# A change to a kernel

A Trainium2 kernel in raw Bass. Each change is traced through the code before it is run; then its result is given, and at the end why.

## The inputs

The reference program's inputs, by name, type and shape:

~~~text
L0_attn_hidden_states: float32 [1, 1024, 256]
L0_attn_ln1_w: float32 [256]
L0_attn_W_in: float32 [256, 770]
L0_attn_conv_w: float32 [4, 512]
L0_attn_conv_b: float32 [512]
L0_attn_dt_bias: float32 [2]
L0_attn_A_log: float32 [2]
L0_attn_D: float32 [2]
L0_attn_norm_w: float32 [256]
L0_attn_W_out: float32 [256, 256]
L0_attn_ln2_w: float32 [256]
L0_attn_w1: float32 [256, 1024]
L0_attn_w3: float32 [256, 1024]
L0_attn_w2: float32 [1024, 256]
L0_ffn_factors: float32 [8, 256, 256]
L0_ffn_bias: float32 [256]
L1_attn_W_Q: float32 [32, 256, 64]
L1_attn_W_K: float32 [8, 256, 64]
L1_attn_W_V: float32 [8, 256, 64]
L1_attn_W_O: float32 [8, 64, 256]
L1_ffn_gate_w: float32 [8, 256]
L1_ffn_w1: float32 [8, 704, 256]
L1_ffn_w3: float32 [8, 704, 256]
L1_ffn_w2: float32 [8, 256, 704]
~~~

## The kernel

This version passes the check below. Parts that the changes do not touch are left out, as marked.

~~~python
from contextlib import ExitStack
import numpy as np
import concourse.bass as bass
from concourse import mybir
F32 = mybir.dt.float32
F32R = mybir.dt.float32r
BF16 = mybir.dt.bfloat16
I32 = mybir.dt.int32
U32 = mybir.dt.uint32
ALU = mybir.AluOpType
ACT = mybir.ActivationFunctionType
AX_X = mybir.AxisListType.X
P = 128
T = 1024
TT = T // P
D = 256
KD = D // P
GT = 4
GROUPS = TT // GT
GW = GT * P
# ... lines 21 to 28 left out
HEADS = 8
DH = 64
QH = 32 // HEADS
QKV = HEADS * DH
QB = QKV // P
E = 8
I = 704
IH = I // 2
IB = (I + P - 1) // P
ILAST = I - (IB - 1) * P
TOP = 2
TILES_MAX = TOP * T // P + E - 1
SLOT_TILES = E * TT + 1
SLOT_W = D + 4
# ... lines 43 to 48 left out
def build(nc, x_in, small_in, const_in, w_in, w_out, f_w13, f_w2, factors, ffn_bias, wq, wk, wv, wo,
          gate, m_w1, m_w3, m_w2, m_w2t, out):
    slots_in = nc.dram_tensor("expert_in", [SLOT_TILES * P, SLOT_W], F32, kind="Internal").ap()
    with ExitStack() as ctx:
        def sb(name, cols, dt=F32):
            return ctx.enter_context(nc.sbuf_tensor(name, [P, cols], dt))
        def sem(name):
            return ctx.enter_context(nc.semaphore(name))
        def view(tensor, start, *dims):
            n = int(np.prod(dims))
            a = tensor[:, start:start + n]
            if len(dims) == 2:
                return a.rearrange("p (a b) -> p a b", a=dims[0])
# ... lines 62 to 68 stand in the diff
        fac_sb = view(early, at, RANK, KD * D); at += RANK * KD * D
        wq_sb = view(early, at, QH, KD * QKV); at += QH * KD * QKV
        zs = view(early, at, KD, T); kv_at = at; at += KD * T
        yg = view(early, at, KD, T); at += KD * T
        xpad = view(early, at, CONV_BLOCKS, T + TAPS - 1); ffn_a = [view(early, at, FB, GW)]
        at += CONV_BLOCKS * (T + TAPS - 1)
        cv = view(early, at, CONV_BLOCKS, T); ffn_a.append(view(early, at, FB, GW))
        at += CONV_BLOCKS * T
        assert at <= 2 * E * KD * I
        mixed_w = view(early, KD * N_IN, KD, D)
        wq_sum = view(early, KD * N_IN + RANK * KD * D, KD, QKV)
        wk_sb = view(early, kv_at, KD, QKV)
        wv_sb = view(early, kv_at + KD * QKV, KD, QKV)
        ew1 = view(early, 0, E, KD * I)
        ew3 = view(early, E * KD * I, E, KD * I)
        at = 0
        fw13 = view(mid, at, 2, KD, FF); at += 2 * KD * FF
        fw2 = view(mid, at, FB, D); at += FB * D
        wout_sb = view(mid, at, KD, D); at += KD * D
        tok = view(mid, at, 2, 2 * P); at += 4 * P
        ddx = view(mid, at, 2, H_SSD * P); at += 4 * P
        ramp = view(mid, at, 2, H_SSD * P); at += 4 * P
        decays = view(mid, at, 2, 4 * P); at += 8 * P
        mt = view(mid, at, 2, H_SSD * P); at += 4 * P
        ce = view(mid, at, 2, H_SSD * P); at += 4 * P
        sq = view(mid, at, 2, H_SSD * P); at += 4 * P
# ... lines 95 to 101 stand in the diff
        zT = view(work, 5120, QB, P)
        wo_sb = view(work, 6144, QB, D)
        sgate = [view(work, 0, GW), view(work, GW, GW)]
        at = 0
        xs = view(work, at, 2, SLOT_W); at += 2 * SLOT_W
        eg = view(work, at, 2, IH); at += I
        ea = view(work, at, 2, I); at += 2 * I
        eaT = view(work, at, 2, IB, P); at += 2 * IB * P
        ey = view(work, at, 2, D); at += 2 * D
        assert at <= 7 * 1024
        cst = sb("cst", N_CONST)
        ident, le_m, gt_m, lt_m, ones = (cst[:, c:c + P] for c in (C_IDENT, C_LE, C_GT, C_LT, C_ONES))
# ... lines 114 to 122 left out
        veps = sb("veps", TT); rstd = sb("rstd", TT)
        veps2 = sb("veps2", TT); rstd2 = sb("rstd2", TT)
        mhalf = sb("mhalf", TT)
# ... lines 126 to 137 left out
        onehot = view(rt_t, 3 * TT * E, TT, TOP, E)
        slot_e = view(rt_t, 5 * TT * E, TT, TOP, E)
        rank_e = view(rt_t, 7 * TT * E, TT, E)
        base_e = view(dts_t, 0, TT + 1, E)
        rs_t = sb("rs", 12 * TT)
        rs = [rs_t[:, i * TT:(i + 1) * TT] for i in range(12)]
        top_f = view(rs_t, 8 * TT, TT, TOP)
        slot_f = view(rs_t, 10 * TT, TT, TOP)
        top_i_t = sb("top_i", TT * 8, U32); top_i = view(top_i_t, 0, TT, 8)
        slot_i_t = sb("slot_i", TOP * TT, U32); slot_i = view(slot_i_t, 0, TT, TOP)
        ecmp = view(bias_sb, 0, 24, E)
        eid_f = bias_sb[:, 216:240]
        eid = sb("eid", 24, I32)
        region = sb("region", 24, I32)
        dest = top_i_t[:, 0:24]
# ... lines 153 to 158 stand in the diff
            xn = view(xn_t, 0, TT, D)
# ... lines 160 to 166 stand in the diff
        split_w = [[view(split_t, (w * 2 + part) * KD * I, KD, I) for part in range(2)] for w in range(2)]
        xsT_t = sb("xsT", 4 * D, F32R)
        xsT = [[view(xsT_t, (2 * part + b) * D, KD, P) for b in range(2)] for part in range(2)]
        ps = ctx.enter_context(nc.psum_tensor("ps", [P, 8, 512], F32))
        s_x = [sem(f"x_loaded{g}") for g in range(GROUPS)]
        s_ident = sem("identity_loaded")
        s_small, s_const, s_win, s_mixw, s_ffnw = (sem(n) for n in (
            "small_loaded", "const_loaded", "win_loaded", "wout_loaded", "ffnw_loaded"))
        s_fac, s_wq, s_kv, s_wo, s_gate = (sem(n) for n in (
            "factors_loaded", "wq_loaded", "kv_loaded", "wo_loaded", "gate_loaded"))
        s_e13, s_e2 = sem("expert_w13_loaded"), sem("expert_w2_loaded")
        s_pad, s_padded = sem("pad_set"), sem("slots_padded")
        s_cbf = sem("bf16_constants")
        s_pool0 = sem("pool_constants")
        s_var, s_rstd, s_hh, s_tr, s_hT = (sem(n) for n in (
            "variance", "rstd", "normalised", "transposed", "feature_major"))
        s_var2, s_rstd2 = sem("variance2"), sem("rstd2")
        s_proj, s_evac, s_conv, s_xbc = (sem(n) for n in ("in_proj", "in_evac", "conv_tap", "conv_silu"))
        s_dtp, s_dtv, s_dta = sem("dt_proj"), sem("dt_vector"), sem("dt_scalar")
        s_decp, s_dec, s_dd = sem("decay_sum"), sem("decay_exp"), sem("decay_dt")
        s_ramp, s_front_tr, s_front_seg, s_front_g = (sem(n) for n in (
            "ramp", "chunk_transposed", "segments", "bc_product"))
        s_tok, s_exp, s_mt, s_ce, s_ddx = (sem(n) for n in ("chunk_tokens", "decays", "mt", "ce", "ddx"))
        s_y, s_st, s_state, s_yg, s_sq, s_ss = (sem(n) for n in (
            "y_sum", "state_sum", "state", "y_gated", "y_squared", "square_sum"))
        s_yv, s_yr = sem("y_variance"), sem("y_rstd")
        s_wn = sem("wout_scaled")
        s_mo, s_r2 = sem("mixer_out"), sem("mixer_residual")
        s_xr = sem("x_plus_residual")
        s_gu, s_sg, s_fa, s_fo, s_x1 = (sem(n) for n in (
            "ffn_gate_up", "ffn_silu", "ffn_act", "ffn_out", "x1"))
# ... lines 198 to 203 stand in the diff
        s_zT, s_ao, s_x3 = sem("zT"), sem("attn_out"), sem("x3")
        s_rT, s_rTc, s_lg, s_lmax, s_lexp, s_chosen, s_cnt = (sem(n) for n in (
            "routed_transposed", "routed_T", "logits", "logit_max", "logit_exp", "chosen", "counts"))
        s_slots, s_scat, s_table, s_dest = sem("slots"), sem("scattered"), sem("tile_table"), sem("destinations")
        s_now, s_idle = sem("slot_tails_ready"), sem("pool_waited")
        s_xs = [sem(f"slot_tile_loaded{b}") for b in range(2)]
        s_ext, s_exT, s_eg, s_eu, s_esg, s_ea = (sem(n) for n in (
            "slot_tile_transposed", "slot_tile_T", "expert_gate", "expert_up", "expert_silu", "expert_act"))
        s_eat, s_eaa, s_ead, s_ey, s_eyc = (sem(n) for n in (
            "act_transposed", "act_T_scalar", "act_T_vector", "expert_y", "expert_y_copied"))
        s_eys = sem("expert_y_scattered")
        s_xhi = sem("slot_tile_hi")
        s_whi = [sem(f"expert_w{w}_hi") for w in (1, 3)]
# ... lines 217 to 229 stand in the diff
                                                                            for fb in range(2)]
        LAST = TILES_MAX - 1
        @block.sync
        def _(sp):
            xv = x_in.rearrange("(t p) d -> p t d", p=P)
            for g in range(GROUPS):
                sp.dma_start(x[:, g * GT:(g + 1) * GT, :], xv[:, g * GT:(g + 1) * GT, :]).then_inc(s_x[g], 16)
            sp.dma_start(win_sb, w_in.rearrange("(k p) n -> p k n", p=P)).then_inc(s_win, 16)
            sp.dma_start(wout_sb, w_out.rearrange("(k p) n -> p k n", p=P)).then_inc(s_mixw, 16)
            sp.dma_start(fac_sb, factors).then_inc(s_fac, 16)
            sp.dma_start(wq_sb, wq).then_inc(s_wq, 16)
            sp.dma_start(fw13, f_w13).then_inc(s_ffnw, 16)
            sp.dma_start(fw2, f_w2.rearrange("(f p) n -> p f n", p=P)).then_inc(s_ffnw, 16)
            sp.dma_start(bias_sb[:, :], ffn_bias).then_inc(s_gate, 16)
            sp.dma_start(gate_sb, gate).then_inc(s_gate, 16)
            sp.wait_ge(s_pad, 1)
            for e in range(E):
                sp.dma_start(slots_in[e * T:(e + 1) * T, :].rearrange("(t p) w -> p t w", p=P),
                             pad[:, :].unsqueeze(1).broadcast_to([P, TT, SLOT_W])).then_inc(s_padded, 16)
            sp.dma_start(slots_in[E * T:, :], pad[:, :]).then_inc(s_padded, 16)
            sp.wait_ge(s_r2, TT)
            sp.dma_start(wk_sb, wk).then_inc(s_kv, 16)
# ... lines 252 to 273 stand in the diff
                tile = nc.sync.value_load(region[0:1, bass.ds(i, 1)], min_val=0, max_val=SLOT_TILES - 1)
                sp.dma_start(xs[:, b], slots_in[bass.ts(tile, P), :]).then_inc(s_xs[b], 16)
            sp.wait_ge(s_table, 1)
# ... lines 277 to 282 stand in the diff
                    sp.wait_ge(s_dest, 2 * j + b + 1)
                    load_slots(2 * j + b + 2, b)
            sp.wait_ge(s_ext, LAST - 1)
            sp.wait_ge(s_dest, LAST - 1)
            load_slots(LAST, 0)
            sp.wait_ge(s_eys, 16 * TILES_MAX)
        @block.gpsimd
        def _(pool):
            n_pool = [0]
            def link(ins):
                n_pool[0] += 1
                ins.then_inc(s_pool, 1)
                pool.wait_ge(s_pool, n_pool[0])
            nc.gpsimd.memset(mhalf[:, :], -0.5).then_inc(s_pool0, 1)
# ... lines 297 to 305 left out
            def rstds(ph, g):
                pool.wait_ge(s_var, GROUPS * ph + g + 1)
                c = slice(g * GT, (g + 1) * GT)
                nc.gpsimd.tensor_tensor(rstd[:, c], veps[:, c], mhalf[:, c], ALU.pow).then_inc(s_rstd, 1)
                if ph == PH_MIX:
                    pool.wait_ge(s_var2, g + 1)
                    nc.gpsimd.tensor_tensor(rstd2[:, c], veps2[:, c], mhalf[:, c],
                                            ALU.pow).then_inc(s_rstd2, 1)
            for g in range(GROUPS):
# ... lines 315 to 344 left out
            nc.gpsimd.tensor_tensor(rstd2[:, :], veps2[:, :], mhalf[:, :], ALU.pow).then_inc(s_yr, 1)
            for g in range(GROUPS):
# ... lines 347 to 350 left out
            pool.wait_ge(s_wq, 16)
            for r in range(1, QH):
                ins = nc.gpsimd.tensor_tensor(wq_sb[:, 0], wq_sb[:, 0], wq_sb[:, r], ALU.add)
                if r < QH - 1:
                    link(ins)
            ins.then_inc(s_wqsum, 1)
            pool.wait_ge(s_gate, 32)
            for g in range(GROUPS):
                rstds(PH_FAC, g)
                for t in range(g * GT, (g + 1) * GT):
                    pool.wait_ge(s_hh, TT * PH_FAC + t + 1)
# ... lines 362 to 377 stand in the diff
                    pool.wait_ge(s_eys, 16 * i)
                    pool.wait_ge(s_idle, i)
                nc.gpsimd.tensor_tensor(rstd2[:, 0:1], mhalf[:, 0:1], mhalf[:, 0:1], ALU.mult).then_inc(s_idle, 1)
                nc.gpsimd.indirect_dma_start(
                    out=out, out_offset=bass.IndirectOffsetOnAxis(ap=dest_now[:, b:b + 1], axis=0),
                    in_=ey[:, b], in_offset=None, compute_op=ALU.add).then_inc(s_eys, 16)
            pool.wait_ge(s_out, (TT + 1) * 16)
            return_rows(0, 0, first=True)
            return_rows(1, 1)
            with pool.Fori(1, LAST // 2) as j:
                for b in range(2):
# ... lines 389 to 391 left out
        def _(act):
# ... lines 393 to 397 left out
            def feature_major(ph, g, scale_col=None):
                act.wait_ge(s_tr, GROUPS * ph + g + 1)
                for k in range(KD):
                    dst = hT[:, k, g * GW:(g + 1) * GW]
                    if scale_col is None:
                        last = nc.scalar.copy(dst, ps[:, k, :])
                    else:
                        last = nc.scalar.activation(dst, ps[:, k, :], ACT.Copy,
                                                    scale=small[:, scale_col + k:scale_col + k + 1])
# ... lines 407 to 414 left out
            def projected(q):
# ... lines 416 to 418 left out
                if fb < 2:
                    last = nc.scalar.activation(zs[:, fb, g * GW:(g + 1) * GW], bank, ACT.Silu)
                else:
                    c = fb - 2
                    nc.scalar.copy(xpad[:, c, TAPS - 1 + g * GW:TAPS - 1 + (g + 1) * GW], bank)
                    last = nc.scalar.activation(
                        cv[:, c, g * GW:(g + 1) * GW], bank, ACT.Identity,
                        scale=small[:, C_CONVW + 4 * c + 3:C_CONVW + 4 * c + 4],
                        bias=small[:, C_CONVB + c:C_CONVB + c + 1])
                last.then_inc(s_evac, 1)
            def convolved(g):
                for c in range(CONV_BLOCKS):
                    act.wait_ge(s_conv, g * 12 + 8 + c + 1)
                    a = cv[:, c, g * GW:(g + 1) * GW]
# ... lines 433 to 454 left out
            for c in range(TT):
# ... lines 456 to 459 left out
                nc.scalar.copy(tok[:, b], ps[:, 0, 0:2 * P]).then_inc(s_tok, 1)
                act.wait_ge(s_front_seg, c + 1)
                nc.scalar.activation(decays[:, b], ps[:, 2, :], ACT.Exp).then_inc(s_exp, 1)
                if c >= 1:
                    squares(c - 1)
            squares(TT - 1)
            feature_major(PH_FFN, 0, C_LN2)
            for q in range(GROUPS * FB):
                if q == FB:
                    feature_major(PH_FFN, 1, C_LN2)
                act.wait_ge(s_gu, q + 1)
                if q >= 2:
                    act.wait_ge(s_fa, q - 1)
                nc.scalar.activation(sgate[q % 2], ps[:, 2 + q % 2, :], ACT.Silu).then_inc(s_sg, 1)
# ... lines 474 to 485 stand in the diff
                act.wait_ge(s_max, u + 1)
                if u >= 4:
                    act.wait_ge(s_pt, u - 3)
                src = ps[:, 2 * (u % 2):2 * (u % 2) + 2, :].rearrange("p a b -> p (a b)")[:, 0:w]
                nc.scalar.activation(probs[u % 4][:, 0:w], src, ACT.Exp, bias=nmax[:, u:u + 1],
                                     accum_out=psums[:, u:u + 1]).then_inc(s_pr, 1)
            def probs_feature_major(u):
                w = (u // HEADS + 1) * P
                act.wait_ge(s_pt, u + 1)
                if u >= 4:
                    act.wait_ge(s_pv, u // 2 - 1)
                nc.scalar.copy(pT[u % 4][:, 0:w],
                               ps[:, 4:6, :].rearrange("p a b -> p (a b)")[:, 0:w]).then_inc(s_pT, 1)
            def z_feature_major(i):
                act.wait_ge(s_pv, (i + 1) * HEADS // 2)
                if i >= 1:
                    act.wait_ge(s_ao, i)
                nc.scalar.copy(zT.rearrange("p a b -> p (a b)"), ps[:, 6 + i % 2, :]).then_inc(s_zT, 1)
            def routed_feature_major(i):
# ... lines 505 to 507 left out
                nc.scalar.copy(routed_T[:, i % 2], ps[:, 6 + i % 2, 0:D]).then_inc(s_rTc, 1)
# ... lines 509 to 527 left out
            def expert_aT(i, b):
                act.wait_ge(s_eat, i + 1)
                nc.scalar.copy(eaT[:, b, 0:4, :].rearrange("p a b -> p (a b)"), ps[:, 4, :]).then_inc(s_eaa, 1)
            def expert_y(i, b, first=False):
# ... lines 532 to 535 left out
                nc.scalar.activation(ey[:, b], ps[:, 6, 0:D], ACT.Copy, scale=w_now[:, b:b + 1]).then_inc(s_eyc, 1)
            def weights_hi(e, w):
                nc.scalar.copy(split_w[w][0].rearrange("p k n -> p (k n)").unsqueeze(1),
                               (ew1, ew3)[w][:, bass.ds(e, 1), :]).then_inc(s_whi[w], 1)
            def expert_of(i):
                return nc.scalar.value_load(eid[0:1, bass.ds(i, 1)], min_val=0, max_val=E - 1)
            def slot_tile_hi(i, b):
                act.wait_ge(s_ext, i + 1)
                nc.scalar.copy(xsT[0][b], ps[:, 7, 0:D].rearrange("p (k t) -> p k t", k=KD)).then_inc(s_xhi, 1)
            def next_weights(i, first=False):
# ... lines 546 to 553 left out
                nc.scalar.copy(idle_act[:, 0:1], mhalf[:, 0:1])
                weights_hi(e, 1)
            act.wait_ge(s_table, 1)
            act.wait_ge(s_e13, 2 * E * 16)
            act.wait_ge(s_out, (TT + 1) * 16)
            act.wait_ge(s_lg, TT)
            nc.scalar.copy(idle_act[:, 1:2], mhalf[:, 0:1])
# ... lines 561 to 583 left out
        def _(dve):
# ... lines 585 to 590 left out
            def variances(ph, src, g):
                for t in range(g * GT, (g + 1) * GT):
                    if ph == PH_FFN:
                        dve.wait_ge(s_r2, t + 1)
                    elif ph == PH_FAC:
                        dve.wait_ge(s_x1, t + 1)
                    elif ph == PH_ATT:
# ... lines 598 to 603 left out
                c = slice(g * GT, (g + 1) * GT)
                if ph == PH_FFN:
                    link(V.tensor_tensor(veps2[:, c], mv[:, c, 0], mv[:, c, 0], ALU.mult))
                    V.scalar_tensor_tensor(veps[:, c], mv[:, c, 1], EPS, veps2[:, c], ALU.add,
                                           ALU.add).then_inc(s_var, 1)
                else:
                    V.tensor_scalar(veps[:, c], mv[:, c, 1], EPS, None, ALU.add).then_inc(s_var, 1)
            def normalise(ph, src, g):
                dve.wait_ge(s_rstd, GROUPS * ph + g + 1)
                for t in range(g * GT, (g + 1) * GT):
                    if ph > 0:
                        dve.wait_ge(s_tr, GROUPS * (ph - 1) + g + 1)
                    if ph == PH_FFN:
                        V.tensor_scalar(hh[:, t, :], src[:, t, :], rstd[:, t:t + 1], None,
                                        ALU.mult).then_inc(s_hh, 1)
                    else:
                        V.tensor_scalar(hh[:, t, :], src[:, t, :], mv[:, t, 0:1], rstd[:, t:t + 1],
                                        ALU.subtract, ALU.mult).then_inc(s_hh, 1)
            for g in range(GROUPS):
                dve.wait_ge(s_x[g], 16)
                variances(PH_MIX, x, g)
            for g in range(GROUPS):
                c = slice(g * GT, (g + 1) * GT)
                dve.wait_ge(s_rstd, g + 1)
                link(V.tensor_tensor(veps2[:, c], rstd[:, c], rstd[:, c], ALU.mult))
                link(V.tensor_tensor(veps2[:, c], veps2[:, c], mv[:, c, 1], ALU.mult))
                V.tensor_scalar(veps2[:, c], veps2[:, c], EPS, None, ALU.add).then_inc(s_var2, 1)
            for g in range(GROUPS):
                c = slice(g * GT, (g + 1) * GT)
                dve.wait_ge(s_rstd2, g + 1)
                link(V.tensor_tensor(rstd2[:, c], rstd2[:, c], rstd[:, c], ALU.mult))
                for t in range(g * GT, (g + 1) * GT):
                    V.tensor_scalar(hh[:, t, :], x[:, t, :], mv[:, t, 0:1], rstd2[:, t:t + 1],
                                    ALU.subtract, ALU.mult).then_inc(s_hh, 1)
            for t in range(TT):
                V.tensor_scalar(xn[:, t, :], x[:, t, :], mv[:, t, 0:1], rstd[:, t:t + 1],
                                ALU.subtract, ALU.mult)
# ... lines 641 to 657 left out
            def convolve(g):
                dve.wait_ge(s_evac, (g + 1) * CONV_BLOCKS)
                for k in range(TAPS - 1):
                    for c in range(CONV_BLOCKS):
                        if k:
                            dve.wait_ge(s_conv, (g * (TAPS - 1) + k - 1) * CONV_BLOCKS + c + 1)
                        a = cv[:, c, g * GW:(g + 1) * GW]
                        V.scalar_tensor_tensor(a, xpad[:, c, k + g * GW:k + (g + 1) * GW],
# ... lines 666 to 745 left out
            normalise(PH_FFN, xn, 1)
            swiglu(0)
            residual(0, s_fo, s_xr, s_x1)
            variances(PH_FAC, x, 0)
            normalise(PH_FAC, x, 0)
            swiglu(1)
            residual(1, s_fo, s_xr, s_x1)
            variances(PH_FAC, x, 1)
            normalise(PH_FAC, x, 1)
            residual(0, s_mx, s_xb, s_x2)
            variances(PH_ATT, x, 0)
            normalise(PH_ATT, x, 0)
# ... lines 758 to 767 stand in the diff
                src = ps[:, 2 * (u % 2):2 * (u % 2) + 2, :].rearrange("p a b -> p (a b)")[:, 0:w]
                V.tensor_reduce(nmax[:, u:u + 1], src, AX_X, ALU.max, negate=True).then_inc(s_max, 1)
            def normalised(u):
                w = (u // HEADS + 1) * P
                dve.wait_ge(s_pr, u + 1)
                V.reciprocal(pinv[:, u:u + 1], psums[:, u:u + 1]).then_inc(s_pinv, 1)
                dve.wait_ge(s_pinv, u + 1)
                V.tensor_scalar(probs[u % 4][:, 0:w], probs[u % 4][:, 0:w], pinv[:, u:u + 1], None,
                                ALU.mult).then_inc(s_pn, 1)
            def add_attention(i):
                dve.wait_ge(s_ao, i + 1)
                V.tensor_tensor(x[:, i, :], x[:, i, :], ps[:, 6 + i % 2, 0:D], ALU.add).then_inc(s_x3, 1)
            iota_e = iota[:, 0:E].unsqueeze(1).broadcast_to([P, TOP, E])
            def route_variance(t):
# ... lines 782 to 784 left out
                V.tensor_scalar(veps[:, t:t + 1], mv[:, t, 1:2], EPS, None, ALU.add).then_inc(s_var, 1)
            def route_normalise(t):
                dve.wait_ge(s_rstd, GROUPS * PH_MOE + t + 1)
                V.tensor_scalar(hh[:, t, :], x[:, t, :], mv[:, t, 0:1], rstd[:, t:t + 1],
                                ALU.subtract, ALU.mult).then_inc(s_hh, 1)
# ... lines 790 to 793 left out
            def route_choice(t):
# ... lines 795 to 799 left out
                link(V.tensor_copy(top_f[:, t, :], top_i[:, t, 0:TOP]))
                link(V.tensor_tensor(onehot[:, t], iota_e, top_f[:, t, :].unsqueeze(2).broadcast_to([P, TOP, E]),
# ... lines 802 to 804 left out
                V.tensor_copy(slot_rows[:, t, D:D + 1], cst[:, C_TOKEN + t:C_TOKEN + t + 1])
                V.tensor_copy(slot_rows[:, t, D + 1:D + 2], top_f[:, t, 0:1])
                link(V.tensor_tensor(rs[3][:, t:t + 1], top_v[:, t, 0:1], top_v[:, t, 1:2], ALU.add))
                link(V.reciprocal(rs[4][:, t:t + 1], rs[3][:, t:t + 1]))
                V.tensor_scalar(slot_rows[:, t, D + 2:], top_v[:, t, 0:TOP], rs[4][:, t:t + 1], None, ALU.mult)
            def route_slots(t):
# ... lines 811 to 815 left out
                link(V.tensor_tensor(slot_e[:, t], onehot[:, t],
                                     rank_e[:, t, :].unsqueeze(1).broadcast_to([P, TOP, E]), ALU.mult))
                link(V.tensor_reduce(slot_f[:, t, :], slot_e[:, t], AX_X, ALU.add))
                V.tensor_copy(slot_i[:, t, :], slot_f[:, t, :]).then_inc(s_slots, 1)
            link(V.tensor_scalar(base_e[:, 0, :], iota[:, 0:E], float(T), None, ALU.mult))
# ... lines 821 to 837 left out
            link(V.scalar_tensor_tensor(rs[9], iota[:, 0:E], -float(T), base_e[:, TT, :], ALU.mult, ALU.add))
# ... lines 839 to 848 left out
            link(V.scalar_tensor_tensor(first_tile, eid_f, float(TT), first_tile, ALU.mult, ALU.subtract))
# ... lines 850 to 857 left out
            def expert_xT(i, b):
                dve.wait_ge(s_xhi, i + 1)
                V.tensor_tensor(xsT[1][b], ps[:, 7, 0:D].rearrange("p (k t) -> p k t", k=KD), xsT[0][b].bitcast(F32),
                                ALU.subtract).then_inc(s_exT, 1)
                now = bass.ds(i, 1)
# ... lines 863 to 867 left out
            def weights_lo(i, w, e):
                dve.wait_ge(s_whi[w], i + 1)
                hi, lo = (a.rearrange("p k n -> p (k n)").unsqueeze(1) for a in split_w[w])
                V.tensor_tensor(lo, (ew1, ew3)[w][:, bass.ds(e, 1), :], hi.bitcast(F32),
                                ALU.subtract).then_inc(s_wlo[w], 1)
            def expert_of(i):
                return nc.vector.value_load(eid[0:1, bass.ds(i, 1)], min_val=0, max_val=E - 1)
            def slot_tails(i, b, first=False):
# ... lines 876 to 878 left out
                now = bass.ds(i, 1)
                V.tensor_copy(dest_now[:, b:b + 1], dest[:, now])
                V.tensor_tensor(w_now[:, b:b + 1], w_first[:, now], w_second[:, now], ALU.add).then_inc(s_now, 1)
            def expert_aT(i, b):
                dve.wait_ge(s_eat, i + 1)
                V.tensor_copy(eaT[:, b, 4, :], ps[:, 5, 0:P])
                V.tensor_copy(eaT[0:ILAST, b, 5, :], ps[0:ILAST, 5, P:2 * P]).then_inc(s_ead, 1)
# ... lines 886 to 915 left out
        def _(pe):
            mm = nc.tensor.matmul
            def transposes(ph, g):
                if ph or g:
                    pe.wait_ge(s_hT, GROUPS * ph + g)
# ... lines 921 to 931 left out
            for q, (g, fb) in enumerate(IN_FILLS):
                if q < 2 * CONV_BLOCKS and q % CONV_BLOCKS == 0:
                    pe.wait_ge(s_hT, g + 1)
                if q == CONV_BLOCKS:
                    for t in range(TT):
                        for k in range(KD):
                            last = mm(ps[:, 6, 64 + H_SSD * t:64 + H_SSD * (t + 1)], hT[:, k, t * P:(t + 1) * P],
# ... lines 939 to 942 left out
                for k in range(KD):
                    last = mm(ps[:, 2 + q % 4, :], win_sb[:, k, fb * P:(fb + 1) * P],
                              hT[:, k, g * GW:(g + 1) * GW], start=(k == 0), stop=(k == KD - 1))
# ... lines 946 to 948 left out
            mm(ps[:, 6, 0:16], gt_m, da, start=True, stop=True)
            mm(ps[:, 6, 16:32], ones, da, start=True, stop=True).then_inc(s_decp, 1)
            def front(c):
                cols = slice(c * P, (c + 1) * P)
# ... lines 953 to 959 left out
                for k in range(2):
                    last = nc.tensor.transpose(ps[:, 0, k * P:(k + 1) * P], cv[:, k, cols], ident)
# ... lines 962 to 966 left out
                mm(ps[:, 2, 0:2 * P], gt_m, rmp, start=True, stop=False)
                mm(ps[:, 2, 0:2 * P], ident_b[:, :], neg_s[:, :], start=False, stop=True)
                mm(ps[:, 2, 2 * P:4 * P], ones, rmp, start=True, stop=True).then_inc(s_front_seg, 1)
                if c >= 1:
                    pe.wait_ge(s_mt, c)
                mm(ps[:, 1, 0:2 * P], cv[:, 1, cols], cv[:, 2:4, cols], start=True, stop=True).then_inc(s_front_g, 1)
            def back(c):
# ... lines 974 to 976 left out
                if c < TT - 1:
                    pe.wait_ge(s_ddx, c + 1)
                    mm(ps[:, 5, 0:2 * P], tok[:, b, P:2 * P], ddx[:, b], start=True, stop=True).then_inc(s_st, 1)
# ... lines 980 to 982 left out
                last = mm(ps[:, 3 + b, 0:2 * P], tok[:, b, 0:P], mt[:, b], start=True, stop=(c == 0))
                if c:
                    pe.wait_ge(s_ce, c)
                    for h in range(H_SSD):
                        last = mm(ps[:, 3 + b, h * P:(h + 1) * P], state[:, b, h], ce[:, b, h * P:(h + 1) * P],
                                  start=False, stop=(h == 1))
                last.then_inc(s_y, 1)
            def square_sum(c):
                pe.wait_ge(s_sq, c + 1)
                for h in range(H_SSD):
                    last = mm(ps[:, 7, c:c + 1], sq[:, c % 2, h * P:(h + 1) * P], ones[:, 0:1],
# ... lines 994 to 1004 left out
            for t in range(TT):
                if t >= 2:
                    pe.wait_ge(s_r2, t - 1)
                for k in range(KD):
                    last = mm(ps[:, 5 + t % 2, 0:D], yg[:, k, t * P:(t + 1) * P], wout_sb[:, k, :],
# ... lines 1010 to 1014 left out
            for g in range(GROUPS):
                pe.wait_ge(s_hT, GROUPS * PH_FFN + g + 1)
                for f in range(FB):
# ... lines 1018 to 1020 left out
                    for w in range(2):
                        for k in range(KD):
                            last = mm(ps[:, 2 + 2 * w + q % 2, :], fw13[:, w, k, f * P:(f + 1) * P],
                                      hT[:, k, g * GW:(g + 1) * GW], start=(k == 0), stop=(k == KD - 1))
                    last.then_inc(s_gu, 1)
                transposes(*((PH_FFN, 1) if g == 0 else (PH_FAC, 0)))
                for t in range(g * GT, (g + 1) * GT):
# ... lines 1028 to 1030 left out
                    for f in range(FB):
                        last = mm(ps[:, 6 + t % 2, 0:D], ffn_a[g][:, f, (t % GT) * P:(t % GT + 1) * P],
# ... lines 1033 to 1035 left out
            for t in range(TT):
                if t == GT:
                    transposes(PH_FAC, 1)
                if t % GT == 0:
                    pe.wait_ge(s_hT, GROUPS * PH_FAC + t // GT + 1)
                pe.wait_ge(*((s_x1, TT - 1 + t) if t < 2 else (s_x2, t - 1)))
                for k in range(KD):
                    last = mm(ps[:, 6 + t % 2, 0:D], hT[:, k, t * P:(t + 1) * P], mixed_w[:, k, :],
                              start=(k == 0), stop=(k == KD - 1))
                last.then_inc(s_mx, 1)
            transposes(PH_ATT, 0)
            pe.wait_ge(s_wqsum, 1)
            pe.wait_ge(s_kv, 32)
            for q in range(GROUPS * 12):
                g, j = divmod(q, 12)
                if q == 9:
                    transposes(PH_ATT, 1)
                if j == 0:
                    pe.wait_ge(s_hT, GROUPS * PH_ATT + g + 1)
# ... lines 1055 to 1061 stand in the diff
                        w = wq_sum if j < 4 else wk_sb
                        last = mm(bank, w[:, k, (j % 4) * P:(j % 4 + 1) * P], hT[:, k, g * GW:(g + 1) * GW],
                                  start=(k == 0), stop=(k == KD - 1))
                    else:
                        t = g * GT + j - 8
# ... lines 1067 to 1083 stand in the diff
            def probs_transposed(u):
                i, n = divmod(u, HEADS)
                pe.wait_ge(s_pn, u + 1)
                if u >= 1:
                    pe.wait_ge(s_pT, u)
                for j in range(i + 1):
                    last = nc.tensor.transpose(ps[:, 4 + j // 4, (j % 4) * P:(j % 4 + 1) * P],
                                               probs[u % 4][:, j * P:(j + 1) * P], ident)
                last.then_inc(s_pt, 1)
            def attended(m):
                i, pair = divmod(m, HEADS // 2)
                pe.wait_ge(s_pT, 2 * m + 2)
                if pair == 0 and i >= 2:
                    pe.wait_ge(s_slots, i - 1)
                for j in range(i + 1):
                    for h in range(2):
                        n = 2 * pair + h
                        last = mm(ps[h * DH:(h + 1) * DH, 6 + i % 2, pair * P:(pair + 1) * P],
                                  v_sb[:, j, n * DH:(n + 1) * DH], pT[(2 * m + h) % 4][:, j * P:(j + 1) * P],
                                  start=(j == 0), stop=(j == i))
                last.then_inc(s_pv, 1)
            def attention_out(i):
                pe.wait_ge(s_zT, i + 1)
                for c in range(QB):
                    last = mm(ps[:, 6 + i % 2, 0:D], zT[:, c, :], wo_sb[:, c, :], start=(c == 0), stop=(c == QB - 1))
                last.then_inc(s_ao, 1)
            pe.wait_ge(s_wo, 16)
            def route_transposed(i):
                pe.wait_ge(s_hh, TT * PH_MOE + i + 1)
# ... lines 1113 to 1115 left out
            def route_logits(i):
                pe.wait_ge(s_rTc, i + 1)
                for k in range(KD):
                    last = mm(ps[:, 6 + i % 2, D:D + E], routed_T[:, i % 2, k * P:(k + 1) * P], gate_sb[:, k, :],
                              start=(k == 0), stop=(k == KD - 1))
                last.then_inc(s_lg, 1)
            def route_counts(i):
                pe.wait_ge(s_chosen, i + 1)
                mm(ps[:, 6 + i % 2, D + E:D + 2 * E], lt_m, chosen[:, i, :], start=True, stop=True)
                mm(ps[:, 6 + i % 2, D + 2 * E:D + 3 * E], ones, chosen[:, i, :], start=True, stop=True).then_inc(s_cnt, 1)
# ... lines 1126 to 1146 left out
            def expert_up(i, b):
                pe.wait_ge(s_exT, i + 1)
                for w, done in enumerate((s_eg, s_eu)):
                    pe.wait_ge(s_wlo[w], i + 1)
                    for a in range(2):
                        for k in range(KD):
                            for px, pw in ((0, 0), (0, 1), (1, 0)):
                                last = mm(ps[:, 2 * w + a, 0:IH], xsT[px][b][:, k, :],
# ... lines 1155 to 1157 left out
            def expert_aT(i, b):
                pe.wait_ge(s_ea, i + 1)
                for c in range(IB):
                    w = min(P, I - c * P)
# ... lines 1162 to 1164 left out
            def expert_down(i, b, first=False):
                e = nc.tensor.value_load(eid[0:1, bass.ds(i, 1)], min_val=0, max_val=E - 1)
# ... lines 1167 to 1170 left out
                we = ew2[:, bass.ds(e, 1), :].rearrange("p e (c n) -> p (e c) n", c=IB)
                for c in range(IB):
                    w = min(P, I - c * P)
                    last = mm(ps[:, 6, 0:D], eaT[0:w, b, c, :], we[0:w, c, :], start=(c == 0), stop=(c == IB - 1))
                last.then_inc(s_ey, 1)
            pe.wait_ge(s_e13, 2 * E * 16)
# ... lines 1177 to 1181 left out
            pe.wait_ge(s_e2, (E + 1) * 16)
# ... lines 1183 to 1212 left out
def kernel(**inputs):
# ... lines 1214 to 1216 left out
    def cols(v, n):
        return v.reshape(n, P).T
    def chunks(w):
        return w.reshape(w.shape[0] // P, P, w.shape[1]).transpose(1, 0, 2)
    small = np.concatenate(
        [cols(a["L0_attn_ln1_w"], 2), cols(a["L0_attn_norm_w"], 2), cols(a["L0_attn_ln2_w"], 2),
         a["L0_attn_conv_w"].reshape(TAPS, CONV_BLOCKS, P).transpose(2, 1, 0).reshape(P, -1),
         cols(a["L0_attn_conv_b"], CONV_BLOCKS)]
        + [np.broadcast_to(a[n][None, :], (P, H_SSD)) for n in ("L0_attn_dt_bias", "L0_attn_A_log", "L0_attn_D")],
        axis=1)
    heads_q = a["L1_attn_W_Q"].reshape(HEADS, QH, KD, P, DH).transpose(3, 1, 2, 0, 4).reshape(P, QH, KD * QKV)
    def heads(w):
        return w.reshape(HEADS, KD, P, DH).transpose(2, 1, 0, 3).reshape(P, KD, QKV)
    def expert_up(w):
        return w.transpose(2, 0, 1).reshape(KD, P, E, I).transpose(1, 2, 0, 3).reshape(P, E, KD * I)
    w2 = a["L1_ffn_w2"].transpose(0, 2, 1)
    full = (IB - 1) * P
    data = {
        "x_in": a["L0_attn_hidden_states"].reshape(T, D),
# ... lines 1236 to 1239 left out
        "f_w13": np.stack([chunks(a["L0_attn_w1"]), chunks(a["L0_attn_w3"])], axis=1),
# ... lines 1241 to 1247 left out
        "gate": a["L1_ffn_gate_w"].T.reshape(KD, P, E).transpose(1, 0, 2),
        "m_w1": expert_up(a["L1_ffn_w1"]),
        "m_w3": expert_up(a["L1_ffn_w3"]),
        "m_w2": w2[:, :full].reshape(E, IB - 1, P, D).transpose(2, 0, 1, 3).reshape(P, E, full // P * D),
        "m_w2t": w2[:, full:].transpose(1, 0, 2),
# ... lines 1253 to 1259 left out
    out = nc.dram_tensor("out", (T + P, D), F32, kind="ExternalOutput").ap()
    build(nc, *args, out)
    r = run(nc, [arrays], core_ids=[0])
    return r.results[0]["out"][:T].reshape(1, T, D)
~~~

## The check

Each version is built for the chip and then run in the instruction-level simulator with its race detector on. The run must end, and the outputs must be finite and agree with the reference within bounds. A version can fail by a data race, a semaphore race, a deadlock, NaN or inf, wrong values, a read of memory that it has not written, or a refusal by the build. The simulator fills memory that was never written with NaN and refuses most reads of bytes that still belong to an earlier tile. The race detector takes semaphore waits and drains, with what follows from them, as order. Queue order serves between TensorE's matmuls and transposes, except in the row-tile case below; on another engine it does not order a compute instruction's write after an earlier compute instruction's read, whatever the distance. It also counts as data races, when nothing orders them, two engines on one PSUM bank and 32-partition quadrant, reads included; two matmuls from different row tiles of one tiling mode into one bank and quadrant; and two Pool instructions in which different Q7 cores both read or both write the same 16 partitions, the cores being counted from each operand's start partition. A wait on an engine's compute instruction covers its earlier compute instructions. Most reads of SBUF or PSUM bytes last written under another tensor's name are refused, padding included.

## Change 1, to the kernel above

~~~diff
--- before.py
+++ after.py
@@ -62,7 +62,14 @@
             if len(dims) == 3:
                 return a.rearrange("p (a b c) -> p a b c", a=dims[0], b=dims[1])
             return a
+        def overlay(name, below, cols):
+            with nc.sbuf_tensor(name + "_below", [P, below], F32):
+                with nc.sbuf_tensor(name, [P, cols], F32R) as t:
+                    return t
+        K_AT = 2 * E * KD * I - HEADS * T
+        k_hi = view(overlay("k_hi", K_AT, HEADS * T), 0, HEADS, T)
         early = sb("early", 2 * E * KD * I)
+        k_lo = view(overlay("k_lo", QB * T, QB * T), 0, QB, T)
         mid = sb("mid", E * IB * D)
         at = 0
         win_sb = view(early, at, KD, N_IN); at += KD * N_IN
@@ -95,7 +102,6 @@
         state = view(mid, at, 2, H_SSD, P); at += 2 * H_SSD * P
         assert at <= E * IB * D
         qT = view(mid, 0, QB, T)
-        kT = view(mid, QB * T, QB, T)
         v_sb = view(mid, 2 * QB * T, TT, QKV)
         ew2 = view(mid, 0, E, IB * D)
         work = sb("work", 7 * 1024)
@@ -153,6 +159,7 @@
         w_first, w_second = bias_sb[:, 0:24], bias_sb[:, 24:48]
         dest_now = slot_i_t[:, 0:2]
         w_now = rs_t[:, 0:2]
+        q_split = view(overlay("q_split", 2 * TT * D + KD * T - HEADS * P, HEADS * P), 0, HEADS, P)
         with nc.sbuf_tensor("rows", [P, 2 * TT * D + KD * T + TT * SLOT_W], F32) as rows_t:
             x = view(rows_t, 0, TT, D)
             xn_t = rows_t[:, TT * D:2 * TT * D]
@@ -160,7 +167,7 @@
             hT_t = rows_t[:, 2 * TT * D:2 * TT * D + KD * T]
             hT = view(hT_t, 0, KD, T)
             slot_rows = view(rows_t, 2 * TT * D + KD * T, TT, SLOT_W); hh = slot_rows[:, :, 0:D]
-        routed_T = view(hT_t, 1024, 2, KD * P)
+        routed_T = view(work, 5632, 2, KD * P)
         probs = [work[:, b * 1024:(b + 1) * 1024] for b in range(3)] + [hT_t[:, 0:1024]]
         pT = [work[:, 3072:4096], work[:, 4096:5120], xn_t[:, 0:1024], xn_t[:, 1024:2048]]
         split_t = sb("split", 4 * KD * I, F32R)
@@ -198,6 +205,7 @@
         s_fsum, s_wqsum = sem("factors_summed"), sem("wq_summed")
         s_xb, s_mx, s_x2 = sem("x_plus_bias"), sem("mixing"), sem("x2")
         s_qkv, s_qa, s_qd = sem("qkv"), sem("qkv_scalar"), sem("qkv_vector")
+        s_kdup, s_qhi, s_qs = sem("k_hi_on_both_halves"), sem("q_hi"), sem("q_split")
         s_sc, s_max, s_pr, s_pt, s_pT, s_pv = (sem(n) for n in (
             "scores", "row_max", "exponentials", "probs_transposed", "pT", "attended"))
         s_pinv, s_pn = sem("sum_reciprocal"), sem("probs_normalised")
@@ -217,13 +225,25 @@
         s_wlo = [sem(f"expert_w{w}_lo") for w in (1, 3)]
         s_out = sem("residual_stored")
         s_dve, s_act, s_pool = sem("vector_chain"), sem("scalar_chain"), sem("pool_chain")
-        def qkv_dst(q):
+        FILLS = GROUPS * 12
+        def is_k(q):
+            return 4 <= q % 12 < 8
+        def scalar_fills(q):
+            return sum(is_k(i) or i % 2 == 0 for i in range(q + 1))
+        def vector_fills(q):
+            return sum(is_k(i) or i % 2 == 1 for i in range(q + 1))
+        def qv_dst(q):
             g, j = divmod(q, 12)
             if j < 4:
                 return qT[:, j, g * GW:(g + 1) * GW], float(DH) ** -0.5
-            if j < 8:
-                return kT[:, j - 4, g * GW:(g + 1) * GW], 1.0
             return v_sb[:, g * GT + j - 8, :], 1.0
+        def k_parts(q):
+            g, j = divmod(q, 12)
+            c = slice(g * GW, (g + 1) * GW)
+            for h in range(2):
+                half, other = slice(h * DH, (h + 1) * DH), slice((1 - h) * DH, (2 - h) * DH)
+                n = 2 * (j - 4) + h
+                yield half, k_hi[half, n, c], k_hi[other, n, c], k_lo[half, j - 4, c]
         block = ctx.enter_context(nc.Block())
         PH_MIX, PH_FFN, PH_FAC, PH_ATT, PH_MOE = range(5)
         IN_FILLS = [(g, fb) for g in range(GROUPS) for fb in range(2, 6)] + [(g, fb) for g in range(GROUPS)
@@ -252,22 +272,23 @@
             sp.dma_start(wv_sb, wv).then_inc(s_kv, 16)
             sp.wait_ge(s_x1, TT)
             sp.dma_start(wo_sb, wo.rearrange("(c p) n -> p c n", p=P)).then_inc(s_wo, 16)
-            sp.wait_ge(s_qa, GROUPS * 6)
-            sp.wait_ge(s_qd, GROUPS * 6)
+            sp.wait_ge(s_qa, scalar_fills(FILLS - 1))
+            sp.wait_ge(s_qd, vector_fills(FILLS - 1))
+            early_w3 = (K_AT - E * KD * I) // (KD * I)
             for e in range(E):
                 sp.dma_start(ew1[:, e], m_w1[:, e]).then_inc(s_e13, 16)
+            for e in range(early_w3):
                 sp.dma_start(ew3[:, e], m_w3[:, e]).then_inc(s_e13, 16)
             sp.dma_start(out[T:, :], pad[:, 0:D]).then_inc(s_out, 16)
             for t in range(TT - 1):
                 sp.wait_ge(s_x3, t + 1)
                 sp.dma_start(out[t * P:(t + 1) * P, :], x[:, t, :]).then_inc(s_out, 16)
             sp.wait_ge(s_sc, TT * HEADS)
-            for e in range(E):
-                if e == 2 * QB * T // (IB * D):
-                    sp.wait_ge(s_pv, TT * HEADS // 2)
+            for e in range(early_w3, E):
+                sp.dma_start(ew3[:, e], m_w3[:, e]).then_inc(s_e13, 16)
+            below_v = 2 * QB * T // (IB * D)
+            for e in range(below_v):
                 sp.dma_start(ew2[:, e, 0:(IB - 1) * D], m_w2[:, e]).then_inc(s_e2, 16)
-            sp.dma_start(mid[0:ILAST, :].rearrange("p (e r) -> p e r", e=E)[:, :, (IB - 1) * D:],
-                         m_w2t).then_inc(s_e2, 16)
             sp.wait_ge(s_x3, TT)
             sp.dma_start(out[(TT - 1) * P:T, :], x[:, TT - 1, :]).then_inc(s_out, 16)
             def load_slots(i, b):
@@ -277,6 +298,10 @@
             sp.wait_ge(s_scat, TOP * TT * 16)
             for b in range(2):
                 load_slots(b, b)
+            for e in range(below_v, E):
+                sp.dma_start(ew2[:, e, 0:(IB - 1) * D], m_w2[:, e]).then_inc(s_e2, 16)
+            sp.dma_start(mid[0:ILAST, :].rearrange("p (e r) -> p e r", e=E)[:, :, (IB - 1) * D:],
+                         m_w2t).then_inc(s_e2, 16)
             with sp.Fori(0, LAST // 2 - 1) as j:
                 for b in range(2):
                     sp.wait_ge(s_ext, 2 * j + b + 1)
@@ -362,16 +387,53 @@
                     nc.gpsimd.tensor_tensor(x[:, t, :], x[:, t, :], bias_sb[:, :], ALU.add).then_inc(s_xb, 1)
             for g in range(GROUPS):
                 rstds(PH_ATT, g)
+            pool.wait_ge(s_rstd, GROUPS * PH_MOE)
+            copies = 0
+            for q in range(FILLS):
+                if is_k(q):
+                    pool.wait_ge(s_qa, scalar_fills(q))
+                    for half, hi, hi_other, lo in k_parts(q):
+                        nc.gpsimd.tensor_copy(hi_other, hi).then_inc(s_kdup, 1)
+                        copies += 1
+                        pool.wait_ge(s_kdup, copies)
+            def split_queries(m):
+                i, pair = divmod(m, HEADS // 2)
+                if m >= HEADS // 2:
+                    pool.wait_ge(s_sc, 2 * (m - HEADS // 2) + 2)
+                for h in range(2):
+                    half, other = slice(h * DH, (h + 1) * DH), slice((1 - h) * DH, (2 - h) * DH)
+                    nc.gpsimd.tensor_copy(q_split[half, 2 * pair + h, :],
+                                          qT[half, pair, i * P:(i + 1) * P]).then_inc(s_qhi, 1)
+                pool.wait_ge(s_qhi, 2 * m + 2)
+                for h in range(2):
+                    half, other = slice(h * DH, (h + 1) * DH), slice((1 - h) * DH, (2 - h) * DH)
+                    nc.gpsimd.tensor_tensor(q_split[other, 2 * pair + h, :], qT[half, pair, i * P:(i + 1) * P],
+                                            q_split[half, 2 * pair + h, :].bitcast(F32), ALU.subtract).then_inc(s_qs, 1)
+                    pool.wait_ge(s_qs, 2 * m + h + 1)
             pool.wait_ge(s_padded, (E + 1) * 16)
-            for t in range(TT):
-                pool.wait_ge(s_var, GROUPS * PH_MOE + t + 1)
-                nc.gpsimd.tensor_tensor(rstd[:, t:t + 1], veps[:, t:t + 1], mhalf[:, t:t + 1],
-                                        ALU.pow).then_inc(s_rstd, 1)
-                pool.wait_ge(s_slots, t + 1)
-                for k in range(TOP):
-                    nc.gpsimd.indirect_dma_start(
-                        out=slots_in, out_offset=bass.IndirectOffsetOnAxis(ap=slot_i[:, t, k:k + 1], axis=0),
-                        in_=slot_rows[:, t, :], in_offset=None).then_inc(s_scat, 16)
+            pool.wait_ge(s_qd, vector_fills(FILLS - 1))
+            for m in range(HEADS // 2):
+                split_queries(m)
+            for i in range(TT + 2):
+                if i + 1 < TT:
+                    for pair in range(2):
+                        split_queries((i + 1) * HEADS // 2 + pair)
+                if i >= 2:
+                    t = i - 2
+                    pool.wait_ge(s_slots, t + 1)
+                    for k in range(TOP):
+                        nc.gpsimd.indirect_dma_start(
+                            out=slots_in, out_offset=bass.IndirectOffsetOnAxis(ap=slot_i[:, t, k:k + 1], axis=0),
+                            in_=slot_rows[:, t, :], in_offset=None).then_inc(s_scat, 16)
+                if 1 <= i <= TT:
+                    t = i - 1
+                    pool.wait_ge(s_var, GROUPS * PH_MOE + t + 1)
+                    nc.gpsimd.tensor_tensor(rstd[:, t:t + 1], veps[:, t:t + 1], mhalf[:, t:t + 1],
+                                            ALU.pow).then_inc(s_rstd, 1)
+                    pool.wait_ge(s_rstd, GROUPS * PH_MOE + t + 1)
+                if i + 1 < TT:
+                    for pair in range(2, 4):
+                        split_queries((i + 1) * HEADS // 2 + pair)
             def return_rows(i, b, first=False):
                 pool.wait_ge(s_eyc, i + 1)
                 if not first:
@@ -474,12 +536,18 @@
             for g in range(GROUPS):
                 feature_major(PH_FAC, g)
             feature_major(PH_ATT, 0)
-            for q in range(0, GROUPS * 12, 2):
+            for q in range(FILLS):
                 if q == 10:
                     feature_major(PH_ATT, 1)
-                act.wait_ge(s_qkv, q + 1)
-                dst, scale = qkv_dst(q)
-                nc.scalar.activation(dst, ps[:, 2 + q % 6, :], ACT.Copy, scale=scale).then_inc(s_qa, 1)
+                if is_k(q):
+                    act.wait_ge(s_qkv, q + 1)
+                    for half, hi, hi_other, lo in k_parts(q):
+                        last = nc.scalar.copy(hi, ps[half, 2 + q % 6, :])
+                    last.then_inc(s_qa, 1)
+                elif q % 2 == 0:
+                    act.wait_ge(s_qkv, q + 1)
+                    dst, scale = qv_dst(q)
+                    nc.scalar.activation(dst, ps[:, 2 + q % 6, :], ACT.Copy, scale=scale).then_inc(s_qa, 1)
             def attend(u):
                 i, n = divmod(u, HEADS)
                 w = (i + 1) * P
@@ -758,10 +826,16 @@
             residual(1, s_mx, s_xb, s_x2)
             variances(PH_ATT, x, 1)
             normalise(PH_ATT, x, 1)
-            for q in range(1, GROUPS * 12, 2):
-                dve.wait_ge(s_qkv, q + 1)
-                dst, scale = qkv_dst(q)
-                V.tensor_scalar(dst, ps[:, 2 + q % 6, :], scale, None, ALU.mult).then_inc(s_qd, 1)
+            for q in range(FILLS):
+                if is_k(q):
+                    dve.wait_ge(s_qa, scalar_fills(q))
+                    for half, hi, hi_other, lo in k_parts(q):
+                        last = V.tensor_tensor(lo, ps[half, 2 + q % 6, :], hi.bitcast(F32), ALU.subtract)
+                    last.then_inc(s_qd, 1)
+                elif q % 2:
+                    dve.wait_ge(s_qkv, q + 1)
+                    dst, scale = qv_dst(q)
+                    V.tensor_scalar(dst, ps[:, 2 + q % 6, :], scale, None, ALU.mult).then_inc(s_qd, 1)
             def row_max(u):
                 w = (u // HEADS + 1) * P
                 dve.wait_ge(s_sc, u + 1)
@@ -1055,7 +1129,10 @@
                 if q == 4:
                     pe.wait_ge(s_x2, TT)
                 if q >= 6:
-                    pe.wait_ge(s_qd if q % 2 else s_qa, (q - 6) // 2 + 1)
+                    if is_k(q - 6) or q % 2:
+                        pe.wait_ge(s_qd, vector_fills(q - 6))
+                    else:
+                        pe.wait_ge(s_qa, scalar_fills(q - 6))
                 for k in range(KD):
                     bank = ps[:, 2 + q % 6, :]
                     if j < 8:
@@ -1067,17 +1144,21 @@
                         last = mm(bank, hT[:, k, t * P:(t + 1) * P], wv_sb[:, k, :],
                                   start=(k == 0), stop=(k == KD - 1))
                 last.then_inc(s_qkv, 1)
-            pe.wait_ge(s_qa, GROUPS * 6)
-            pe.wait_ge(s_qd, GROUPS * 6)
+            pe.wait_ge(s_qa, scalar_fills(FILLS - 1))
+            pe.wait_ge(s_qd, vector_fills(FILLS - 1))
+            pe.wait_ge(s_kdup, GROUPS * HEADS)
             def scores(u):
                 i, n = divmod(u, HEADS)
                 half = slice(64 * (n % 2), 64 * (n % 2) + 64)
                 if u >= 2:
                     pe.wait_ge(s_pr, u - 1)
+                pe.wait_ge(s_qs, 2 * (u // 2) + 2)
                 for a in range(i // 4 + 1):
                     w = min((i + 1) * P - a * 512, 512)
-                    mm(ps[:, 2 * (u % 2) + a, 0:w], qT[half, n // 2, i * P:(i + 1) * P],
-                       kT[half, n // 2, a * 512:a * 512 + w], start=True, stop=(a < i // 4))
+                    mm(ps[:, 2 * (u % 2) + a, 0:w], q_split[:, n, :], k_hi[:, n, a * 512:a * 512 + w],
+                       start=True, stop=False)
+                    mm(ps[:, 2 * (u % 2) + a, 0:w], q_split[half, n, :], k_lo[half, n // 2, a * 512:a * 512 + w],
+                       start=False, stop=(a < i // 4))
                 c = (i % 4) * P
                 mm(ps[:, 2 * (u % 2) + i // 4, c:c + P], ident_b[:, :], neg_a[:, :],
                    start=False, stop=True).then_inc(s_sc, 1)
~~~

### Trace

1. Hunks in order.
   - `overlay`: new tensors `k_hi` (over `early`) and `k_lo` (over `mid`). `kT` goes.
   - `q_split` over `rows`; `routed_T` moves into `work`.
   - New semaphores `s_kdup`, `s_qhi`, `s_qs`. `qkv_dst` becomes `scalar_fills`, `vector_fills`, `qv_dst`, `k_parts`.
   - Sync: `ew3` splits at `early_w3`; `ew2` splits at `below_v`; the `s_pv` wait goes.
   - Pool: K copies, query splits and a reordered routing loop.
   - ScalarE and VectorE: both handle every K fill.
   - TensorE: refill waits and two score matmuls per bank, reading `q_split`, `k_hi`, `k_lo`.

2. Addresses. `K_AT` = 2·8·2·704 − 8·1024 = 14336, so `k_hi` covers early[14336:22528], ending where `early` ends. `overlay` frees its tensors before `early = sb(...)`, so both start at one base. `k_lo` is mid[4096:8192], the old `kT` range; `qT` ends at 4096 and `v_sb` starts at 8192. `q_split` starts 4096+2048−1024 = 5120 into `rows`, which is hT_t[1024:2048]. No peak grows. Using a handle after its context exits also occurs with `rows_t`.

3. Does `routed_T` at work[5632:6144] hit anything? `zT` is 5120 to 5632, `wo_sb` starts at 6144, `pT` ends at 5120, and the expert buffers end at 4680. The range is unused.

4. Does `k_hi` destroy live `early` data? `wv_sb` ends at kv_at+2048, and the layout assert bounds what precedes. Only `xpad`, `cv` and `ffn_a` can reach 14336. The FFN matmuls reading `ffn_a` precede the QKV matmuls on TensorE, and the first `k_hi` write waits on `s_qkv`, which covers them.

5. Fills. K fills are q = 4..7 and 16..19. `scalar_fills(23)` = 8 K + 8 even others = 16; `vector_fills(23)` = 16.
   - q=4: ScalarE copies both halves of bank 6 and increments once (third increment). VectorE waits `scalar_fills(4)` = 3, subtracts, and makes `s_qd` 3 (after q=1, 3).
   - TensorE q=10 refills bank 6 after `vector_fills(4)` = 3, so both readers are finished. q=6 waits `s_qa` 1; q=7 waits `s_qd` 1.
   - Could two engines read one bank together? VectorE's wait on `s_qa` closes that.
   - At q=10 ScalarE runs `feature_major(PH_ATT, 1)` after fills 0,2,4..8, all issued before TensorE's transposes at q=9. No cycle.

6. Operands. `lo` takes `ps[half]` and `hi` on the same half, one PSUM input only. The halves start at 0 or 64. F32R outputs and `.bitcast(F32)` subtraction already appear with `xsT`. Pool touches no PSUM.

7. Pool cores. Each K copy shifts 64 partitions and is followed by `pool.wait_ge(s_kdup, copies)`. The earlier full-width Pool work is fenced by `pool.wait_ge(s_rstd, GROUPS * PH_MOE)` = 8 increments (4 phases × 2). In `split_queries` the two copies touch disjoint halves; `s_qhi` 2m+2 is awaited before the subtractions, and each subtraction is followed by an `s_qs` wait. The routing `pow` is followed by its own `s_rstd` wait. No unordered pair remains.

8. Is `hT` still read when `q_split` is first written? Pool waits `s_qd` 16; VectorE's increment for q=23 follows `s_qkv` 24, so every reader is done. ScalarE's `qT` fills 12 and 14 precede the `s_qa` value awaited for q=19.

9. Reuse of `q_split`. For m=4 Pool waits `s_sc` ≥ 2, that is heads 0 and 1 of row 0, the readers of those slots. For m=31 it waits 56, row 6's last pair. TensorE for u=63 waits `s_qs` 64, reached after m=31. `s_kdup` reaches 2·4·2 = 16 = GROUPS·HEADS.

10. Arithmetic. Head n holds q_hi on its half and q_lo on the other; `k_hi` is on both halves. The K=128 product gives q_hi·k_hi + q_lo·k_hi, and the K=64 one adds q_hi·k_lo. Only the first has `start=True`; the mask matmul closes the group in the bank that it writes. The K=64 row tile is 0 for even u (banks 0,1) and 64 for odd u (banks 2,3), so different row tiles of that one tiling mode never share a bank here.

11. Sync DMAs. `early_w3` = 3072//1408 = 2; `ew3` 0 and 1 end at 14080, below `k_hi`. The rest follow `s_sc` 64. `below_v` = 8192//1536 = 5, ending at 7680; `qT` and `k_lo` are finished by `s_sc` 64. The removed `s_pv` wait protected `v_sb`: the later blocks follow `s_x3` 8, which follows `s_ao` 8 and so all attention matmuls. `xs` over `probs` is covered likewise. Counts stay 16 DMAs on `s_e13` and 9 on `s_e2`. Each expert range is rewritten under its own name before being read; the last block reads only partitions 0:64.

12. `split` and `xsT` later overlay `q_split`. ScalarE waits `s_lg` 8 first, after all score matmuls. Closed.

13. Deadlock in the Pool loop? Trip i splits pairs 0,1 of row i+1 (`s_sc` 8i+4), waits `s_slots` for i−2, `s_var` for i−1, does the `pow`, then pairs 2,3 (`s_sc` 8i+8). While Pool waits for token tile i−1, TensorE can still score all of row i and four heads of row i+1. `attended` for row i needs `s_slots` of i−2, which needs the `pow` of trip i−1; that needs only row i−1 scores and older results. Trips 7 to 9 split nothing.

14. A new edge: `s_rstd` for tile t, t ≤ 5, now needs `s_sc` ≥ 8t+12, four heads of row t+1. If VectorE reached `route_normalise(t)` before `row_max` of head 1 of row t+1, it would hang. The calling order is left out. `attention_out(t)` needs row t's last probabilities, so routing falls some heads into row t+1. The printed lines show no cycle.

15. Weighing. Buffers, counts, banks and core fences close. The riskiest new access is `q_split` over `hT`, closed by `pool.wait_ge(s_qd, vector_fills(FILLS - 1))`. The remaining doubt is the left-out interleaving of step 14, a possible deadlock, and builder rules for F32R at K=64, on which the Trainium skill does not say. The forecast is a pass.

Verdict before the run: it passes the check (chance of passing: 80 in 100).

### Result

The version failed with a data race.

~~~text
RaceCondition: Serialization hazard (Pool instruction with Q7 core 4 reading SBUF partitions 64-79 then Pool instruction with Q7 core 0 reading SBUF partitions 64-79): the earlier instruction completes at semaphore $192 >= 32 and engine Pool has only waited for $192 >= 0 when the current instruction issues; two Q7 cores both reading, or both writing, the same 16 SBUF partitions at the same time can corrupt data and hang the Pool engine (seen on trn2 hardware). Make the Pool engine wait for the earlier instruction's completion before it issues the current one.
Earlier instruction:
I-538 :  PL DMACopy out=[dt.float32@expert_in_set:[[260, 8320], [1, 260]]] in=[dt.float32@rows_set+6144:[[8224, 128], [1, 260]], dt.uint32@slot_i_set+1:[[16, 128], [1, 1]], R[Pool_last_index_536]] queue=qPoolDynamic mode=Copy oob_is_err=True cce_op=AluOpType.bypass single_packet=False ant_dge_precooked=False  update:S[scattered]+=16
Current instruction:
I-544 :  PL TensorCopy out=[dt.float32r@q_split_set+66176:[[1024, 64], [1, 128]]] in=[dt.float32@mid_set+788864:[[12288, 64], [1, 128]]]  update:S[q_hi]++1
~~~

## Trying a fix

The message pairs the second scatter of token tile 0 (I-538, index column 1, `s_scat` complete at 32) with a query copy on Pool. I-544's input offset 788864 is 64·12288 + 2·1024 + 3·128: partition 64, pair 2, row 3. Hence it is `split_queries(14)`, h = 1, in trip i = 2. Cores are counted from the operand's start: the 128-partition scatter reads 64-79 with core 4, the copy with core 0. The `s_rstd` wait after the `pow` does not cover a DMA's completion, and `s_scat` has been waited only to 0. Step 7 fenced compute instructions and omitted these DMAs. The change's interleaving set it off. The repair needs the full `s_scat` count before the next split; placed before pairs 2 and 3, it also covers the next trip's pairs. The full-width `pow` matches cores.

~~~diff
--- before.py
+++ after.py
@@ -433,4 +433,6 @@
                     pool.wait_ge(s_rstd, GROUPS * PH_MOE + t + 1)
                 if i + 1 < TT:
+                    if i >= 2:
+                        pool.wait_ge(s_scat, TOP * 16 * (i - 1))
                     for pair in range(2, 4):
                         split_queries((i + 1) * HEADS // 2 + pair)
~~~

In trip i the scatters of tiles 0 to i−2 total 32·(i−1) increments, so the wait counts every scatter issued so far, and later ones follow it. Trips 2 to 6 are covered; trips 7 to 9 split nothing after scattering. The DMAs need nothing from Pool's later work, so the wait adds no cycle. The remaining risk is a later fault hidden by this stop, in the expert loads or the left-out interleaving. A pass is likely. Chance of passing: 86 in 100.

The patched version passed the check.

The pass confirms that the race between scatter and query copies was the fault, and no later fault showed in the check; the patched version was not run on a chip. The patch cures it. In trips 2 to 6 the splits of pairs 2 and 3 no longer overlap that trip's scatters. The wait also holds the h = 0 copy, whose operands start at partition 0, so it comes slightly earlier than the shifted copy needs.

## Why change 1 failed

The rule comes from the check: two Pool instructions race when different Q7 cores both read, or both write, the same 16 partitions, unless Pool waits for the earlier one's completion. Before the change, the scatters' compute neighbour in the loop was the `pow` on `rstd[:, t:t + 1]`, which starts at partition 0 like the scatter, so each core met its own partitions and no wait was needed.

The hazard is real on trn2. Whether this pair overlaps on a chip is unclear (not run): the awaited `pow` lies between, and the message does not show whether the scatter's index reads are finished then.

The trace in hindsight. Step 7 went wrong: "No unordered pair remains." It checked copies, subtractions and the `pow`, but left out `nc.gpsimd.indirect_dma_start`, which the change placed between them.

Step 13 listed the trip's waits and passed over the scatters too. The print showed enough: each scatter increments only `s_scat`, whose only printed wait, `sp.wait_ge(s_scat, TOP * TT * 16)`, is on sync. The h = 1 copy that follows has `half` = 64:128.

Step 15 repeated step 7's error in "core fences close". Its doubts (deadlock, F32R at K = 64) did not appear in the result; the patched version keeps that loop order and those matmuls and passes.

To carry over. When Pool compute on operands starting at partition 64 is interleaved with Pool-issued indirect DMAs over 128 partitions, count the DMA as a Pool instruction and look for a Pool wait on its own completion semaphore before the shifted operand.
